# A change to a kernel

A Trainium2 kernel in Tile for eight cores. Each change is traced through the code before it is run; then its result is given, and at the end why.

## The reference

~~~python
import numpy as np
import jax
import jax.numpy as jnp
def _softmax(x, axis=-1):
    return jax.nn.softmax(x, axis=axis)
def _gelu(x):
    return jax.nn.gelu(x, approximate=True)
def _silu(x):
    return jax.nn.silu(x)
def _sigmoid(x):
    return jax.nn.sigmoid(x)
def _layernorm(x, axis=-1, eps=1e-05):
    m = jnp.mean(x, axis=axis, keepdims=True)
    v = jnp.var(x, axis=axis, keepdims=True)
    return (x - m) / jnp.sqrt(v + eps)
def _scatter_add(tgt, idx, src, axis=0):
    return tgt.at[idx].add(src)
def _segment_sum(src, seg, n):
    return jax.ops.segment_sum(src, seg, n)
kernel_name = 'mk_seq_postln_d1_jaxref_r8_803af0'
def setup_float32(seed: int=0):
    np.random.seed(seed)
    _w = jnp.asarray
    def _L0_attn_setup():
        import jax, jax.numpy as jnp
        import numpy as np
        NUM_HEADS = 16
        HIDDEN = 128
        HEAD_DIM = HIDDEN // NUM_HEADS
        def _rope_cos_sin(S, head_dim):
            inv = 1.0 / 10000.0 ** (jnp.arange(0, head_dim, 2, dtype=jnp.float32) / head_dim)
            t = jnp.arange(S, dtype=jnp.float32)
            ang = jnp.outer(t, inv)
            return (jnp.cos(ang), jnp.sin(ang))
        def _apply_rope(x, cos, sin):
            B, S, nh, hd = x.shape
            xr = x[..., 0::2]
            xi = x[..., 1::2]
            c = cos[None, :, None, :]
            s = sin[None, :, None, :]
            or_ = xr * c - xi * s
            oi_ = xr * s + xi * c
            return jnp.stack([or_, oi_], axis=-1).reshape(B, S, nh, hd)
        key = jax.random.key(0)
        k1, k2, k3, k4, k5 = jax.random.split(key, 5)
        std = 1.0 / np.sqrt(HIDDEN)
        return {'x': jax.random.normal(k1, (2, 256, HIDDEN), dtype=jnp.float32), 'wq': jax.random.normal(k2, (HIDDEN, HIDDEN), dtype=jnp.float32) * std, 'wk': jax.random.normal(k3, (HIDDEN, HIDDEN), dtype=jnp.float32) * std, 'wv': jax.random.normal(k4, (HIDDEN, HIDDEN), dtype=jnp.float32) * std, 'wo': jax.random.normal(k5, (HIDDEN, HIDDEN), dtype=jnp.float32) * std}
    _L0_attn_in = _L0_attn_setup()
    def _L0_ffn_setup():
        import jax, jax.numpy as jnp
        import numpy as np
        key = jax.random.key(0)
        kx, kw = jax.random.split(key)
        x = jax.random.normal(kx, (32, 512, 128), dtype=jnp.float32)
        weight = jax.random.normal(kw, (128, 128), dtype=jnp.float32) * 0.01
        return {'x': x, 'weight': weight}
    _L0_ffn_in = _L0_ffn_setup()
    _d = {'L0_attn_x': _L0_attn_in['x'], 'L0_attn_wq': _L0_attn_in['wq'], 'L0_attn_wk': _L0_attn_in['wk'], 'L0_attn_wv': _L0_attn_in['wv'], 'L0_attn_wo': _L0_attn_in['wo'], 'L0_ffn_weight': _L0_ffn_in['weight']}
    _x0 = _d['L0_attn_x']
    _d['L0_attn_x'] = jax.random.normal(jax.random.fold_in(jax.random.key(0), 1), (16, 512, 128), dtype=_x0.dtype)
    del _x0
    return _d
def reference_float32(L0_attn_x, L0_attn_wq, L0_attn_wk, L0_attn_wv, L0_attn_wo, L0_ffn_weight):
    def _L0_attn_ref(x, wq, wk, wv, wo):
        import jax, jax.numpy as jnp
        import numpy as np
        NUM_HEADS = 16
        HIDDEN = 128
        HEAD_DIM = HIDDEN // NUM_HEADS
        def _rope_cos_sin(S, head_dim):
            inv = 1.0 / 10000.0 ** (jnp.arange(0, head_dim, 2, dtype=jnp.float32) / head_dim)
            t = jnp.arange(S, dtype=jnp.float32)
            ang = jnp.outer(t, inv)
            return (jnp.cos(ang), jnp.sin(ang))
        def _apply_rope(x, cos, sin):
            B, S, nh, hd = x.shape
            xr = x[..., 0::2]
            xi = x[..., 1::2]
            c = cos[None, :, None, :]
            s = sin[None, :, None, :]
            or_ = xr * c - xi * s
            oi_ = xr * s + xi * c
            return jnp.stack([or_, oi_], axis=-1).reshape(B, S, nh, hd)
        B, S, H = x.shape
        nh, hd = (NUM_HEADS, HEAD_DIM)
        xq = jnp.einsum('bsh,oh->bso', x, wq).reshape(B, S, nh, hd)
        xk = jnp.einsum('bsh,oh->bso', x, wk).reshape(B, S, nh, hd)
        xv = jnp.einsum('bsh,oh->bso', x, wv).reshape(B, S, nh, hd)
        cos, sin = _rope_cos_sin(S, hd)
        xq = _apply_rope(xq.astype(jnp.float32), cos, sin).astype(x.dtype)
        xk = _apply_rope(xk.astype(jnp.float32), cos, sin).astype(x.dtype)
        scores = jnp.einsum('bqhd,bkhd->bhqk', xq, xk) / np.sqrt(hd)
        probs = jax.nn.softmax(scores.astype(jnp.float32), axis=-1).astype(xq.dtype)
        out = jnp.einsum('bhqk,bkhd->bqhd', probs, xv).reshape(B, S, nh * hd)
        return jnp.einsum('bso,ho->bsh', out, wo)
    def _L0_ffn_ref(x, weight):
        import jax, jax.numpy as jnp
        import numpy as np
        b_weight = jnp.sign(weight)
        return jnp.einsum('bsi,oi->bso', x, b_weight)
    x = L0_attn_x
    x = _layernorm(x + _L0_attn_ref(x, L0_attn_wq, L0_attn_wk, L0_attn_wv, L0_attn_wo), axis=-1)
    x = _layernorm(x + _L0_ffn_ref(x, L0_ffn_weight), axis=-1)
    return x
_drawn_inputs = setup_float32
def setup_float32(seed=0):
    import zlib
    import numpy as np
    out = dict(_drawn_inputs(seed))
    spreads = {}
    factors = {}
    for name, (base, spread) in spreads.items():
        noise = np.random.default_rng([zlib.crc32(name.encode()), seed]).standard_normal(out[name].shape)
        drawn = base * np.exp(spread * noise) if base else spread * noise
        out[name] = jnp.asarray(drawn.astype(out[name].dtype))
    for name, factor in factors.items():
        out[name] = (out[name] * factor).astype(out[name].dtype)
    return out
def setup_inputs():
    return {k: jnp.asarray(v).astype(jnp.bfloat16) for k, v in setup_float32(0).items()}
def reference(**inputs):
    out = reference_float32(**{k: v.astype(jnp.float32) for k, v in inputs.items()})
    return jax.tree.map(lambda v: v.astype(jnp.bfloat16), out)
~~~

## The kernel

This version passes the check below. Lines that stand in the diff are not repeated here, as marked.

~~~python
import ml_dtypes
import numpy as np
import concourse.bass as bass
# ... lines 4 to 261 stand in the diff
~~~

## The check

Each version is built for the chip and then run in the instruction-level simulator with its race detector on. The run must end, and the outputs must be finite and agree with the reference within bounds. A version can fail by a data race, a semaphore race, a deadlock, NaN or inf, wrong values, a read of memory that it has not written, or a refusal by the build. The simulator fills memory that was never written with NaN and refuses most reads of bytes that still belong to an earlier tile. Tile gives a tile its slot at its first write; tiles of one tag take their slots in the order in which the code first writes them, while other ready work may be reordered; a deadlock over slots is found when the kernel is built.

## Change 1, to the kernel above

~~~diff
--- before.py
+++ after.py
@@ -4,258 +4,393 @@
 from concourse import mybir
 F32 = mybir.dt.float32
 BF16 = mybir.dt.bfloat16
+I32 = mybir.dt.int32
 ALU = mybir.AluOpType
 ACTF = mybir.ActivationFunctionType
+AX = mybir.AxisListType
+ENG = mybir.EngineType
 S = 512
 H = 128
 NH = 16
 HD = 8
 EPS = 1e-5
-QB = 256
-NBLK = 4
-BANKS = 32
 GRP = 3
+BLOCKS = [(0, 0, 256), (0, 256, 256), (1, 0, 256), (1, 256, 128), (1, 384, 128)]
+GUARD_G = 8
+LIMIT = 70.0
 def input_shard_spec():
     return {"L0_attn_x": (("core_a", "core_b", "hbm"), None, None)}
 def _consts():
-    ident = np.eye(128, dtype=np.float32)
-    swap = np.zeros((128, 128), np.float32)
-    for j in range(128):
-        swap[j ^ 1, j] = 1.0
-    cen = ident - 1.0 / 128.0
-    sel = np.zeros((128, 4, 128), np.float32)
-    for j in range(4):
-        for a in range(4):
-            sel[32 * j + a, a, :] = 1.0
     o = np.arange(128)
     inv = 1.0 / 10000.0 ** (np.arange(0, HD, 2, dtype=np.float32) / HD)
     ang = np.outer(inv[(o % HD) // 2], np.arange(S, dtype=np.float32))
     cos = np.cos(ang)
     sin = np.sin(ang) * np.where(o % 2 == 0, -1.0, 1.0)[:, None]
     kmask = np.zeros((128, 4), np.float32)
+    hsum = np.zeros((128, NH), np.float32)
     for r in range(128):
         kmask[r, (r % 32) // 8] = 1.0
-    a = np.concatenate([ident, swap, kmask, cen], axis=1)
-    b = np.concatenate([cos, sin], axis=1)
-    c = sel.reshape(128, 512)
-    bf = lambda v: np.ascontiguousarray(v.astype(ml_dtypes.bfloat16))
-    return bf(a), bf(b), bf(c)
+        hsum[r, r // 8] = 1.0
+    bf = lambda v: np.ascontiguousarray(np.concatenate(v, axis=1).astype(ml_dtypes.bfloat16))
+    return bf([cos[:, :256], sin[:, :256], kmask, hsum]), bf([cos[:, 256:], sin[:, 256:]])
 def kernel(tc, ins, outs):
     nc = tc.nc
     x, wq, wk, wv, wo, wf = (ins[k] for k in ("L0_attn_x", "L0_attn_wq", "L0_attn_wk", "L0_attn_wv", "L0_attn_wo", "L0_ffn_weight"))
     out = outs[0]
-    ca, cb, ccst = _consts()
-    ca_d = nc.inline_tensor(ca, "cst_a")
-    cb_d = nc.inline_tensor(cb, "cst_b")
-    cc_d = nc.inline_tensor(ccst, "cst_c")
+    c0, c1 = _consts()
+    c0_d = nc.inline_tensor(c0, "cst_0")
+    c1_d = nc.inline_tensor(c1, "cst_1")
+    scale = float(1.0 / np.sqrt(HD))
     with (
         tc.sbuf_pool(name="cst", bufs=1) as cst,
         tc.sbuf_pool(name="work", bufs=2) as work,
-        tc.sbuf_pool(name="pp", bufs=6) as pp,
+        tc.sbuf_pool(name="pp", bufs=GUARD_G + 6) as pp,
         tc.psum_pool(name="ps", bufs=2) as ps,
         tc.psum_pool(name="pacc", bufs=1) as pacc,
         tc.psum_pool(name="pm", bufs=1) as pm,
+        tc.manual_schedule(engines={ENG.PE, ENG.Activation, ENG.DVE, ENG.SP}),
     ):
-        ca_t = cst.tile([128, ca.shape[1]], BF16, name="ca_t")
-        cb_t = cst.tile([128, 2, S], BF16, name="cb_t")
-        sel_t = cst.tile([128, 4, 128], BF16, name="sel_t")
+        c0_t = cst.tile([128, c0.shape[1]], BF16, name="c0_t")
+        c1_t = cst.tile([128, c1.shape[1]], BF16, name="c1_t")
         w_t = {n: cst.tile([128, 128], BF16, name=f"w_{n}") for n in ("q", "k", "v", "o", "f")}
         x_t = cst.tile([128, 2, 4, H], BF16, name="x_t")
-        nc.sync.dma_start(out=w_t["q"][:], in_=wq[:, :])
-        nc.scalar.dma_start(out=ca_t[:], in_=ca_d[:, :])
         nc.sync.dma_start(out=x_t[:, 0], in_=x[0].rearrange("(p t) h -> p t h", t=4))
         nc.scalar.dma_start(out=w_t["k"][:], in_=wk[:, :])
-        nc.sync.dma_start(out=cb_t[:], in_=cb_d[:, :].rearrange("p (c s) -> p c s", c=2))
-        nc.scalar.dma_start(out=w_t["v"][:], in_=wv[:, :])
-        nc.sync.dma_start(out=sel_t[:], in_=cc_d[:, :].rearrange("p (c s) -> p c s", c=4))
+        nc.sync.dma_start(out=w_t["q"][:], in_=wq[:, :])
+        nc.scalar.dma_start(out=c0_t[:], in_=c0_d[:, :])
+        nc.sync.dma_start(out=w_t["v"][:], in_=wv[:, :])
+        nc.sync.dma_start(out=c1_t[:], in_=c1_d[:, :])
         nc.sync.dma_start(out=x_t[:, 1], in_=x[1].rearrange("(p t) h -> p t h", t=4))
         nc.sync.dma_start(out=w_t["o"][:], in_=wo[:, :])
         nc.sync.dma_start(out=w_t["f"][:], in_=wf[:, :])
-        ident = ca_t[:, 0:128]
-        swap = ca_t[:, 128:256]
-        kmask = ca_t[:, 256:260]
-        cen = ca_t[:, 260:388]
-        negm = cst.tile([128, 2, S], BF16, name="negm")
+        tabs = [[c0_t[:, 0:256], c0_t[:, 256:512]], [c1_t[:, 0:256], c1_t[:, 256:512]]]
+        kmask = c0_t[:, 512:516]
+        hsum = c0_t[:, 516:532]
+        ident_t = cst.tile([128, 128], BF16, name="ident_t")
+        swap_t = cst.tile([128, 128], BF16, name="swap_t")
+        ones_t = cst.tile([128, 128], BF16, name="ones_t")
+        warm = cst.tile([128, 1], BF16, name="warm")
+        nhalf = cst.tile([128, 2], F32, name="nhalf")
         vpad = cst.tile([128, 2, 4, NH, 32], BF16, name="vpad")
-        nc.gpsimd.memset(negm[:], 0.0)
-        nc.gpsimd.memset(vpad[:, 0], 0.0)
-        nc.gpsimd.memset(vpad[:, 1], 0.0)
+        onT_slow = cst.tile([128, 2, S], BF16, name="onT_slow")
+        ident, swap = ident_t[:], swap_t[:]
+        nc.gpsimd.memset(ones_t[:], 1.0)
+        nc.gpsimd.affine_select(out=ident_t[:], in_=ones_t[:], compare_op=ALU.is_equal, fill=0.0, base=0, pattern=[[-1, 128]], channel_multiplier=1)
+        nc.vector.memset(warm[:], 0.0)
+        nc.scalar.activation(warm[:], warm[:], ACTF.Exp)
+        iv = ident_t[:].rearrange("p (i two) -> p i two", two=2)
+        sv = swap_t[:].rearrange("p (i two) -> p i two", two=2)
+        nc.vector.tensor_copy(out=sv[:, :, 0], in_=iv[:, :, 1])
+        nc.vector.tensor_copy(out=sv[:, :, 1], in_=iv[:, :, 0])
+        nc.gpsimd.memset(nhalf[:], -0.5)
         vp = vpad[:].rearrange("p b k (g i) c -> p (b k) g i c", i=2)
-        nc.gpsimd.memset(vp[:, :, :, 0, 16:17], 1.0)
-        nc.gpsimd.memset(vp[:, :, :, 1, 24:25], 1.0)
+        for b in range(2):
+            nc.gpsimd.memset(vpad[:, b], 0.0)
+            nc.gpsimd.memset(vp[:, 4 * b:4 * b + 4, :, 0, 16:17], 1.0)
+            nc.gpsimd.memset(vp[:, 4 * b:4 * b + 4, :, 1, 24:25], 1.0)
+        nc.gpsimd.memset(onT_slow[:], 0.0)
         wT = cst.tile([128, 5, 128], BF16, name="wT")
         xT = cst.tile([128, 2, S], BF16, name="xT")
         st = ps.tile([128, GRP, 1024], BF16, name="st", tag="S")
-        for n, (w, m) in enumerate((("q", ident), ("q", swap), ("k", ident), ("k", swap))):
-            nc.tensor.transpose(st[:, 0, n * 128:(n + 1) * 128], w_t[w][:], m)
         for t in range(4):
             nc.tensor.transpose(st[:, 1, t * 128:(t + 1) * 128], x_t[:, 0, t], ident)
-        nc.tensor.transpose(st[:, 2, 0:128], w_t["v"][:], ident)
-        nc.scalar.copy(out=wT[:, 0:4], in_=st[:, 0, 0:512].rearrange("p (n c) -> p n c", n=4))
-        nc.vector.tensor_copy(out=xT[:, 0].rearrange("h (p t) -> h t p", t=4), in_=st[:, 1, 0:512].rearrange("h (t p) -> h t p", t=4))
-        nc.scalar.copy(out=wT[:, 4], in_=st[:, 2, 0:128])
+        for n, (w, m) in enumerate((("k", ident), ("k", swap), ("q", ident), ("q", swap))):
+            nc.tensor.transpose(st[:, (0, 0, 2, 2)[n], (n % 2) * 128:(n % 2 + 1) * 128], w_t[w][:], m)
+        def xT_half(b, hf, src):
+            nc.vector.tensor_copy(out=xT[:, b].rearrange("h (p t) -> h t p", t=4)[:, :, 64 * hf:64 * hf + 64], in_=src.rearrange("h (t p) -> h t p", t=4)[:, :, 64 * hf:64 * hf + 64])
+        xT_half(0, 0, st[:, 1, 0:512])
+        nc.scalar.copy(out=wT[:, 0:2], in_=st[:, 0, 0:256].rearrange("p (n c) -> p n c", n=2))
+        nc.scalar.copy(out=wT[:, 2:4], in_=st[:, 2, 0:256].rearrange("p (n c) -> p n c", n=2))
+        xT_half(0, 1, st[:, 1, 0:512])
         q_t = cst.tile([128, 2, S], BF16, name="q_t")
         k_t = cst.tile([128, 2, S], BF16, name="k_t")
         kz = cst.tile([128, 4, 2, S], BF16, name="kz")
-        cos, sin = cb_t[:, 0], cb_t[:, 1]
-        def rope(dst, pa, pb):
-            t1 = work.tile([128, S], BF16, name="t1")
-            t2 = work.tile([128, S], BF16, name="t2")
-            nc.vector.tensor_mul(t1[:], pa, cos)
-            nc.vector.tensor_mul(t2[:], pb, sin)
-            nc.vector.tensor_add(dst, t1[:], t2[:])
-        def vproj(b, pv):
-            for kt in range(4):
-                nc.tensor.matmul(pv[:, kt * 128:(kt + 1) * 128], lhsT=xT[:, b, kt * 128:(kt + 1) * 128], rhs=wT[:, 4], start=True, stop=True)
-            for kt in range(4):
-                for i in range(2):
-                    src = pv[:, kt * 128:(kt + 1) * 128].rearrange("p (g i d) -> p g i d", i=2, d=8)[:, :, i]
-                    dst = vpad[:, b, kt].rearrange("p (g i) c -> p g i c", i=2)[:, :, i, 8 * i:8 * i + 8]
-                    nc.vector.tensor_copy(out=dst, in_=src)
+        sq = cst.tile([128, 2, 2, S], BF16, name="sq")
+        def mask(b, hf, a):
+            sl = slice(hf * 256, hf * 256 + 256)
+            nc.vector.tensor_scalar(kz[:, a, b, sl], k_t[:, b, sl], kmask[:, a:a + 1], None, ALU.mult)
+        h0 = slice(0, 256)
         pj = ps.tile([128, GRP, S], F32, name="pj", tag="S")
         pk = pm.tile([128, S], F32, name="pk", tag="M")
-        nc.tensor.matmul(pj[:, 0], lhsT=wT[:, 2], rhs=xT[:, 0], start=True, stop=True)
-        nc.tensor.matmul(pj[:, 1], lhsT=wT[:, 3], rhs=xT[:, 0], start=True, stop=True)
-        nc.tensor.matmul(pj[:, 2], lhsT=wT[:, 0], rhs=xT[:, 0], start=True, stop=True)
-        nc.tensor.matmul(pk[:], lhsT=wT[:, 1], rhs=xT[:, 0], start=True, stop=True)
-        rope(k_t[:, 0], pj[:, 0], pj[:, 1])
-        nc.vector.tensor_scalar(kz[:, 0, 0], k_t[:, 0], kmask[:, 0:1], None, ALU.mult)
-        rope(q_t[:, 0], pj[:, 2], pk[:])
-        for a in range(1, 4):
-            nc.vector.tensor_scalar(kz[:, a, 0], k_t[:, 0], kmask[:, a:a + 1], None, ALU.mult)
-        pv = pm.tile([128, S], F32, name="pv", tag="M")
-        vproj(0, pv)
-        def late_setup():
-            xs = pm.tile([128, 1024], BF16, name="xs", tag="M")
-            for t in range(4):
-                nc.tensor.transpose(xs[:, t * 128:(t + 1) * 128], x_t[:, 1, t], ident)
-            nc.vector.tensor_copy(out=xT[:, 1].rearrange("h (p t) -> h t p", t=4), in_=xs[:, 0:512].rearrange("h (t p) -> h t p", t=4))
-            for dst, n in ((k_t, 2), (q_t, 0)):
-                t1 = work.tile([128, S], BF16, name="t1")
-                t2 = work.tile([128, S], BF16, name="t2")
-                for m, t, tab in ((n, t1, cos), (n + 1, t2, sin)):
-                    pa = pm.tile([128, S], F32, name="pa", tag="M")
-                    nc.tensor.matmul(pa[:], lhsT=wT[:, m], rhs=xT[:, 1], start=True, stop=True)
-                    nc.vector.tensor_mul(t[:], pa[:], tab)
-                nc.vector.tensor_add(dst[:, 1], t1[:], t2[:])
-            for a in range(4):
-                nc.vector.tensor_scalar(kz[:, a, 1], k_t[:, 1], kmask[:, a:a + 1], None, ALU.mult)
-            pv = pm.tile([128, S], F32, name="pv1", tag="M")
-            vproj(1, pv)
+        ev = work.tile([128, 2, 256], BF16, name="ev")
+        ta = work.tile([128, 2, 256], BF16, name="ta")
+        tb = work.tile([128, 2, 256], BF16, name="tb")
+        nc.tensor.matmul(pj[:, 0, 0:256], lhsT=wT[:, 0], rhs=xT[:, 0, h0], start=True, stop=True)
+        nc.tensor.matmul(pj[:, 1, 0:256], lhsT=wT[:, 1], rhs=xT[:, 0, h0], start=True, stop=True)
+        nc.tensor.matmul(pj[:, 2, 0:256], lhsT=wT[:, 2], rhs=xT[:, 0, h0], start=True, stop=True)
+        nc.tensor.matmul(pk[:, 0:256], lhsT=wT[:, 3], rhs=xT[:, 0, h0], start=True, stop=True)
+        nc.scalar.copy(out=ev[:, 0], in_=pj[:, 1, 0:256])
+        nc.scalar.copy(out=ev[:, 1], in_=pk[:, 0:256])
+        nc.vector.tensor_mul(ta[:, 0], pj[:, 0, 0:256], tabs[0][0])
+        nc.vector.tensor_mul(tb[:, 0], ev[:, 0], tabs[0][1])
+        nc.vector.tensor_mul(ta[:, 1], pj[:, 2, 0:256], tabs[0][0])
+        nc.vector.tensor_add(k_t[:, 0, h0], ta[:, 0], tb[:, 0])
+        nc.vector.tensor_mul(tb[:, 1], ev[:, 1], tabs[0][1])
+        mask(0, 0, 0)
+        nc.vector.tensor_add(q_t[:, 0, h0], ta[:, 1], tb[:, 1])
+        mask(0, 0, 1)
+        def rope_half(dst, n, b, hf):
+            sl = slice(hf * 256, hf * 256 + 256)
+            pa = pm.tile([128, 2, 256], F32, name="pa", tag="M")
+            for m in range(2):
+                nc.tensor.matmul(pa[:, m], lhsT=wT[:, n + m], rhs=xT[:, b, sl], start=True, stop=True, skip_group_check=True)
+            t1 = work.tile([128, 2, 256], BF16, name="t1")
+            for m in range(2):
+                nc.vector.tensor_mul(t1[:, m], pa[:, m], tabs[hf][m])
+            nc.vector.tensor_add(dst[:, b, sl], t1[:, 0], t1[:, 1])
+        def squares(b):
+            nc.gpsimd.tensor_tensor(out=sq[:, 0, b], in0=q_t[:, b], in1=q_t[:, b], op=ALU.mult)
+            nc.gpsimd.tensor_tensor(out=sq[:, 1, b], in0=k_t[:, b], in1=k_t[:, b], op=ALU.mult)
+        def wv_t():
+            t = pm.tile([128, 1024], BF16, name="wvp", tag="M")
+            nc.tensor.transpose(t[:, 0:128], w_t["v"][:], ident)
+            nc.vector.tensor_copy(out=wT[:, 4], in_=t[:, 0:128])
+        def x1_t():
+            t = pm.tile([128, 1024], BF16, name="xp", tag="M")
+            for i in range(4):
+                nc.tensor.transpose(t[:, i * 128:(i + 1) * 128], x_t[:, 1, i], ident)
+            xT_half(1, 0, t[:, 0:512])
+            xT_half(1, 1, t[:, 0:512])
+        def vproj(b):
+            pv = pm.tile([128, S], F32, name="pv", tag="M")
+            for kt in range(4):
+                nc.tensor.matmul(pv[:, kt * 128:(kt + 1) * 128], lhsT=xT[:, b, kt * 128:(kt + 1) * 128], rhs=wT[:, 4], start=True, stop=True, skip_group_check=True)
+            for i in range(2):
+                src = pv[:].rearrange("p (g i d) -> p g i d", i=2, d=8)[:, :, i]
+                dst = vpad[:, b].rearrange("p k (g i) c -> p (k g) i c", i=2)[:, :, i, 8 * i:8 * i + 8]
+                nc.vector.tensor_copy(out=dst, in_=src)
         r1 = cst.tile([128, 2, 128], BF16, name="r1")
         r2 = cst.tile([128, 2, 128], BF16, name="r2")
-        def ffn_setup():
+        mT = cst.tile([128, 128], BF16, name="mT")
+        def ffn_a():
             s1 = work.tile([128, 128], BF16, name="s1")
             s2 = work.tile([128, 128], BF16, name="s2")
-            mT = work.tile([128, 128], BF16, name="mT")
             nc.gpsimd.tensor_single_scalar(s1[:], w_t["f"][:], 0.0, ALU.is_gt)
             nc.gpsimd.tensor_single_scalar(s2[:], w_t["f"][:], 0.0, ALU.is_lt)
             nc.gpsimd.tensor_tensor(out=s1[:], in0=s1[:], in1=s2[:], op=ALU.subtract)
             nc.gpsimd.tensor_tensor(out=mT[:], in0=s1[:], in1=ident, op=ALU.add)
+        mm = cst.tile([128, 128], BF16, name="mm")
+        def ffn_b():
             pt = pm.tile([128, 1024], BF16, name="pt", tag="M")
             nc.tensor.transpose(pt[:, 0:128], mT[:], ident)
-            mm = work.tile([128, 128], BF16, name="mm")
             nc.vector.tensor_copy(out=mm[:], in_=pt[:, 0:128])
+            nc.vector.tensor_scalar(r1[:, 1], ident, -1.0 / 128.0, None, ALU.add)
+        def ffn_c():
             pg = pm.tile([128, S], F32, name="pg", tag="M")
-            nc.tensor.matmul(pg[:, 0:128], lhsT=cen, rhs=mm[:], start=True, stop=True)
+            nc.tensor.matmul(pg[:, 0:128], lhsT=r1[:, 1], rhs=mm[:], start=True, stop=True)
             nc.vector.tensor_copy(out=r1[:, 0], in_=pg[:, 0:128])
-            nc.vector.tensor_copy(out=r1[:, 1], in_=ident)
+        def ffn_d():
             ph = pm.tile([128, S], F32, name="ph", tag="M")
             nc.tensor.matmul(ph[:, 0:256], lhsT=w_t["o"][:], rhs=r1[:].rearrange("p a c -> p (a c)"), start=True, stop=True)
             nc.vector.tensor_copy(out=r2[:].rearrange("p a c -> p (a c)"), in_=ph[:, 0:256])
-        seq = [(blk, a, kp, j) for blk in range(NBLK) for a in range(4) for kp in range(2) for j in range(4)]
+        gst = {}
+        def guard_a():
+            pn = pm.tile([128, 2, 8, NH], F32, name="pn", tag="M")
+            for n in range(2):
+                for t in range(8):
+                    nc.tensor.matmul(pn[:, n, t], lhsT=sq[:, n, t // 4, (t % 4) * 128:(t % 4 + 1) * 128], rhs=hsum, start=True, stop=True, skip_group_check=True)
+            nm = work.tile([128, 2, NH], BF16, name="nm")
+            nc.vector.tensor_reduce(out=nm[:], in_=pn[:].rearrange("p n t h -> p n h t"), axis=AX.X, op=ALU.max)
+            gst["nm"] = nm
+        def guard_b():
+            pt = pm.tile([128, 2, 128], BF16, name="gt", tag="M")
+            for n in range(2):
+                nc.tensor.transpose(pt[0:NH, n], gst["nm"][:, n], ident)
+            m2 = work.tile([128, 2], F32, name="m2")
+            nc.vector.tensor_reduce(out=m2[0:NH], in_=pt[0:NH], axis=AX.X, op=ALU.max)
+            m1 = work.tile([128, 1], F32, name="m1")
+            big = work.tile([128, 1], BF16, name="big")
+            nc.vector.tensor_tensor(out=m1[0:NH], in0=m2[0:NH, 0:1], in1=m2[0:NH, 1:2], op=ALU.mult)
+            nc.vector.tensor_scalar(m1[0:NH], m1[0:NH], (LIMIT / scale) ** 2, None, ALU.is_le)
+            nc.vector.tensor_scalar(big[0:NH], m1[0:NH], -1.0, 1.0, ALU.mult, ALU.add)
+            gst["big"] = big
+        flag = cst.tile([1, 1], I32, name="flag")
+        def guard_c():
+            pf = pm.tile([128, S], F32, name="pf", tag="M")
+            nc.tensor.matmul(pf[0:1, 0:1], lhsT=gst["big"][0:NH], rhs=ones_t[0:NH, 0:1], start=True, stop=True)
+            nc.vector.tensor_copy(out=flag[:], in_=pf[0:1, 0:1])
+        def slow_softmax():
+            qs = cst.tile([128, 128], BF16, name="sl_q")
+            ks = cst.tile([128, 4, S], BF16, name="sl_k")
+            vs = cst.tile([128, 4, NH, 32], BF16, name="sl_v")
+            pq = cst.tile([128, S], BF16, name="sl_p")
+            pqT = cst.tile([128, 4, 128], BF16, name="sl_pT")
+            mx = cst.tile([128, 1], F32, name="sl_m")
+            sm = cst.tile([128, NH], F32, name="sl_s")
+            on = cst.tile([128, 128], BF16, name="sl_on")
+            with tc.For_i(0, 8, 1) as it:
+                qf = q_t[:].rearrange("p b s -> p (b s)")
+                nc.vector.tensor_copy(out=qs[:], in_=qf[:, bass.ds(it * 128, 128)])
+                bi = it // 4
+                nc.vector.tensor_copy(out=ks[:], in_=kz[:].rearrange("p a b s -> p b a s")[:, bass.ds(bi, 1)].rearrange("p b a s -> p (b a) s"))
+                nc.vector.tensor_copy(out=vs[:].rearrange("p k h c -> p (k h c)"), in_=vpad[:].rearrange("p b k h c -> p b (k h c)")[:, bass.ds(bi, 1)].rearrange("p b f -> p (b f)"))
+                av = pacc.tile([128, 128], F32, name="sl_av", tag="A")
+                for h in range(NH):
+                    j, a = h // 4, h % 4
+                    rows = slice(32 * j, 32 * j + 32)
+                    sp = ps.tile([128, GRP, 512], F32, name="sl_sp", tag="S")
+                    nc.tensor.matmul(sp[:, 0], lhsT=qs[rows, :], rhs=ks[rows, a], start=True, stop=True)
+                    nc.vector.tensor_reduce(out=mx[:], in_=sp[:, 0], axis=AX.X, op=ALU.max)
+                    nc.vector.tensor_scalar(mx[:], mx[:], -scale, None, ALU.mult)
+                    nc.scalar.activation(pq[:], sp[:, 0], ACTF.Exp, bias=mx[:], scale=scale, accum_out=sm[:, h:h + 1])
+                    pt = pm.tile([128, 4, 128], BF16, name="sl_pt", tag="M")
+                    for kt in range(4):
+                        nc.tensor.transpose(pt[:, kt], pq[:, kt * 128:(kt + 1) * 128], ident)
+                    nc.vector.tensor_copy(out=pqT[:], in_=pt[:])
+                    c = 8 * (a % 2)
+                    for kt in range(4):
+                        nc.tensor.matmul(av[:, 8 * h:8 * h + 8], lhsT=pqT[:, kt], rhs=vs[:, kt, h, c:c + 8], start=kt == 0, stop=kt == 3, skip_group_check=True)
+                nc.vector.reciprocal(sm[:], sm[:])
+                nc.vector.tensor_mul(on[:].rearrange("p (h d) -> p h d", d=8), av[:].rearrange("p (h d) -> p h d", d=8), sm[:].unsqueeze(2).to_broadcast([128, NH, 8]))
+                pt = pm.tile([128, 1024], BF16, name="sl_ot", tag="M")
+                nc.tensor.transpose(pt[:, 0:128], on[:], ident)
+                nc.vector.tensor_copy(out=onT_slow[:].rearrange("p b s -> p (b s)")[:, bass.ds(it * 128, 128)], in_=pt[:, 0:128])
+            nc.vector.memset(q_t[:], 0.0)
+            for p in ptiles.values():
+                nc.vector.memset(p[:], 1.0)
+            for b in range(2):
+                for i in range(2):
+                    nc.vector.memset(vpad[:, b].rearrange("p k (g i) c -> p (k g) i c", i=2)[:, :, i, 8 * i:8 * i + 8], 0.0)
+        def guard():
+            fv = nc.values_load(flag[0:1, 0:1], min_val=0, max_val=NH)
+            with tc.If(fv > 0):
+                slow_softmax()
+        seq = []
+        quads = []
+        for blk, (b, q0, qn) in enumerate(BLOCKS):
+            nk = 512 // qn
+            order = [(a, kp) for kp in range(4 // nk) for a in range(4)] if blk == 0 else [(a, kp) for a in range(4) for kp in range(4 // nk)]
+            for a, kp in order:
+                quads.append((blk, a, kp, len(seq)))
+                seq += [(blk, a, kp, j) for j in range(4)]
         groups = [seq[i:i + GRP] for i in range(0, len(seq), GRP)]
         ptiles = {}
         acc = {}
-        scale = float(1.0 / np.sqrt(HD))
         def scores(g):
             sp = ps.tile([128, GRP, 512], F32, name="sp", tag="S")
             p = pp.tile([128, GRP, 512], BF16, name="p", tag="P")
             grp = groups[g]
-            for c, (blk, a, kp, j) in enumerate(grp):
-                b, q0 = blk // 2, (blk % 2) * QB
-                rows = slice(32 * j, 32 * j + 32)
-                nc.tensor.matmul(sp[:, c].rearrange("p (k q) -> p k q", k=2), lhsT=sel_t[rows, a], rhs=negm[rows, b, q0:q0 + QB].unsqueeze(1).to_broadcast([32, 2, QB]), start=True, stop=False, skip_group_check=True)
-            for h in range(2):
+            for h in range(4):
                 for c, (blk, a, kp, j) in enumerate(grp):
-                    b, q0 = blk // 2, (blk % 2) * QB
+                    b, q0, qn = BLOCKS[blk]
+                    nk = 512 // qn
+                    if h >= nk:
+                        continue
                     rows = slice(32 * j, 32 * j + 32)
-                    kt = 2 * kp + h
-                    nc.tensor.matmul(sp[:, c, h * QB:(h + 1) * QB], lhsT=kz[rows, a, b, kt * 128:(kt + 1) * 128], rhs=q_t[rows, b, q0:q0 + QB], start=False, stop=True, skip_group_check=True)
+                    kt = nk * kp + h
+                    nc.tensor.matmul(sp[:, c, h * qn:(h + 1) * qn], lhsT=kz[rows, a, b, kt * 128:(kt + 1) * 128], rhs=q_t[rows, b, q0:q0 + qn], start=True, stop=True, skip_group_check=True)
             n = len(grp)
             nc.scalar.activation(p[:, 0:n], sp[:, 0:n], ACTF.Exp, scale=scale)
             ptiles[g] = p
-        def av(g):
-            p = ptiles.pop(g)
-            done = None
-            for h in range(2):
-                for c, (blk, a, kp, j) in enumerate(groups[g]):
-                    if blk not in acc:
-                        acc[blk] = pacc.tile([128, 2, QB], F32, name="acc", tag="A")
-                    b = blk // 2
-                    kt = 2 * kp + h
-                    nc.tensor.matmul(acc[blk][32 * j:32 * j + 32, a // 2], lhsT=vpad[:, b, kt, 4 * j + a], rhs=p[:, c, h * QB:(h + 1) * QB], start=(a % 2 == 0 and kt == 0), stop=(a % 2 == 1 and kt == 3), skip_group_check=True, tile_position=(0, 32 * j))
-                    if (a, kt, j) == (3, 3, 3):
-                        done = blk
-            if done is not None:
-                post(done)
-        def post(blk):
-            b, q0 = blk // 2, (blk % 2) * QB
-            av_s = work.tile([128, 2, QB], BF16, name="av_s")
-            for p in range(2):
-                nc.vector.tensor_copy(out=av_s[:, p], in_=acc[blk][:, p])
-            tok = pm.tile([128, 2, 2, 128], BF16, name="tok", tag="M")
-            for t in range(2):
+        later = []
+        def av(quad, g):
+            blk, a, kp, first = quad
+            b, q0, qn = BLOCKS[blk]
+            nk = 512 // qn
+            if blk not in acc:
+                acc[blk] = pacc.tile([128, 2, qn], F32, name="acc", tag="A")
+            for h in range(nk):
+                kt = nk * kp + h
+                for j in range(4):
+                    p = ptiles[(first + j) // GRP]
+                    nc.tensor.matmul(acc[blk][32 * j:32 * j + 32, a // 2], lhsT=vpad[:, b, kt, 4 * j + a], rhs=p[:, (first + j) % GRP, h * qn:(h + 1) * qn], start=(a % 2 == 0 and kt == 0), stop=(a % 2 == 1 and kt == 3), skip_group_check=True, tile_position=(0, 32 * j))
+            if quad is quads[-1] or quads[quads.index(quad) + 1][0] != blk:
+                post(blk, g)
+        def post(blk, g):
+            b, q0, qn = BLOCKS[blk]
+            T = qn // 128
+            last = blk == len(BLOCKS) - 1
+            av_s = work.tile([128, 2, qn], BF16, name="av_s")
+            tk = {}
+            def s_a():
                 for p in range(2):
-                    nc.tensor.transpose(tok[:, t, p], av_s[:, p, t::2], ident)
-            tv = tok[:].rearrange("q t p (j c) -> q (t p j) c", j=4)
-            rec = work.tile([128, 16, 2], F32, name="rec")
-            nc.vector.reciprocal(rec[:], tv[:, :, 16:32:8])
-            on = work.tile([128, 2, 4, 2, 2, 8], BF16, name="on")
-            for t in range(2):
-                for p in range(2):
-                    nc.vector.tensor_mul(on[:, t, :, p], tok[:, t, p].rearrange("q (j c) -> q j c", j=4)[:, :, 0:16].rearrange("q j (i d) -> q j i d", i=2), rec[:].rearrange("q (t p j) i -> q t p j i", t=2, p=2)[:, t, p].unsqueeze(3).to_broadcast([128, 4, 2, 8]))
-            onT_p = pm.tile([128, 2, 128], BF16, name="onT_p", tag="M")
-            for t in range(2):
-                nc.tensor.transpose(onT_p[:, t], on[:, t].rearrange("q j p i d -> q (j p i d)"), ident)
-            onT = work.tile([128, 2, 128], BF16, name="onT")
-            nc.vector.tensor_copy(out=onT[:], in_=onT_p[:])
-            u = pm.tile([128, 2, 2, 128], F32, name="u", tag="M")
-            for t in range(2):
-                o2 = u[:, t].rearrange("p a c -> p (a c)")
-                nc.tensor.matmul(o2, lhsT=xT[:, b, q0 + t:q0 + QB:2], rhs=r1[:].rearrange("p a c -> p (a c)"), start=True, stop=False, skip_group_check=True)
-                nc.tensor.matmul(o2, lhsT=onT[:, t], rhs=r2[:].rearrange("p a c -> p (a c)"), start=False, stop=True, skip_group_check=True)
-            st6 = work.tile([128, 4, 6], F32, name="st6")
-            mv = work.tile([128, 4, 2], F32, name="mv")
-            for n in range(4):
-                nc.vector.bn_stats(st6[:, n], u[:, n // 2, n % 2])
-            for n in range(4):
-                nc.vector.bn_aggr(mv[:, n], st6[:, n])
-            m4 = mv[:].rearrange("p (t a) s -> p t a s", a=2)
-            vv = work.tile([128, 2], F32, name="vv")
-            rs = work.tile([128, 2], F32, name="rs")
-            nc.vector.tensor_scalar(vv[:], m4[:, :, 1, 1], EPS, EPS, ALU.add, ALU.mult)
-            nc.vector.tensor_tensor(out=vv[:], in0=vv[:], in1=m4[:, :, 0, 1], op=ALU.add)
-            nc.scalar.activation(rs[:], vv[:], ACTF.Ln)
-            nc.scalar.activation(rs[:], rs[:], ACTF.Exp, scale=-0.5)
-            res = cst.tile([128, 2, 128], BF16, name=f"res{blk}")
-            for t in range(2):
-                nc.vector.tensor_scalar(res[:, t], u[:, t, 0], mv[:, 2 * t, 0:1], rs[:, t:t + 1], ALU.subtract, ALU.mult)
-            every = cst.tile([128, 8, 256], BF16, name=f"every{blk}")
-            with tc.collective(replica_groups=[list(range(8))], shared_outs=[every[:]], sems=1) as cc:
-                (recv,) = cc.sems
-                inc = cc.remote_dma_broadcast_einops(every[:], res[:].rearrange("p t c -> p (t c)"), remote_sem=recv, repeat="R p f -> S p R f")
-                cc.wait_inc(recv, inc, acquire=[every[:]])
-            ov = out.rearrange("(r b) (k p t) h -> b k p r (t h)", b=2, k=2, p=128)
-            nc.sync.dma_start(out=ov[b, q0 // QB], in_=every[:])
-        lag = 2
-        for g in range(len(groups)):
+                    nc.vector.tensor_copy(out=av_s[:, p], in_=acc[blk][:, p])
+            def s_b():
+                tok = pm.tile([128, T, 2, 128], BF16, name="tok", tag="M")
+                for t in range(T):
+                    for p in range(2):
+                        nc.tensor.transpose(tok[:, t, p], av_s[:, p, t::T], ident)
+                tv = tok[:].rearrange("q t p (j c) -> q (t p j) c", j=4)
+                rec = work.tile([128, 8 * T, 2], F32, name="rec")
+                nc.vector.reciprocal(rec[:], tv[:, :, 16:32:8])
+                on = work.tile([128, T, 4, 2, 2, 8], BF16, name="on")
+                for t in range(T):
+                    for p in range(2):
+                        nc.vector.tensor_mul(on[:, t, :, p], tok[:, t, p].rearrange("q (j c) -> q j c", j=4)[:, :, 0:16].rearrange("q j (i d) -> q j i d", i=2), rec[:].rearrange("q (t p j) i -> q t p j i", t=T, p=2)[:, t, p].unsqueeze(3).to_broadcast([128, 4, 2, 8]))
+                tk["on"] = on
+            def s_d():
+                onT_p = pm.tile([128, T, 128], BF16, name="onT_p", tag="M")
+                for t in range(T):
+                    nc.tensor.transpose(onT_p[:, t], tk["on"][:, t].rearrange("q j p i d -> q (j p i d)"), ident)
+                onT = work.tile([128, T, 128], BF16, name="onT")
+                nc.vector.tensor_tensor(out=onT[:], in0=onT_p[:], in1=onT_slow[:, b, q0:q0 + qn].rearrange("o (p t) -> o t p", t=T), op=ALU.add)
+                tk["onT"] = onT
+            def s_e():
+                u = pm.tile([128, T, 2, 128], F32, name="u", tag="M")
+                for t in range(T):
+                    o2 = u[:, t].rearrange("p a c -> p (a c)")
+                    nc.tensor.matmul(o2, lhsT=xT[:, b, q0 + t:q0 + qn:T], rhs=r1[:].rearrange("p a c -> p (a c)"), start=True, stop=False, skip_group_check=True)
+                    nc.tensor.matmul(o2, lhsT=tk["onT"][:, t], rhs=r2[:].rearrange("p a c -> p (a c)"), start=False, stop=True, skip_group_check=True)
+                st6 = work.tile([128, 2 * T, 6], F32, name="st6")
+                mv = work.tile([128, 2 * T, 2], F32, name="mv")
+                for n in range(2 * T):
+                    nc.vector.bn_stats(st6[:, n], u[:, n // 2, n % 2])
+                for n in range(2 * T):
+                    nc.vector.bn_aggr(mv[:, n], st6[:, n])
+                m4 = mv[:].rearrange("p (t a) s -> p t a s", a=2)
+                vv = work.tile([128, T], F32, name="vv")
+                rs = work.tile([128, T], F32, name="rs")
+                nc.vector.tensor_scalar(vv[:], m4[:, :, 1, 1], EPS, EPS, ALU.add, ALU.mult)
+                nc.vector.tensor_tensor(out=vv[:], in0=vv[:], in1=m4[:, :, 0, 1], op=ALU.add)
+                nc.gpsimd.tensor_tensor(out=rs[:], in0=vv[:], in1=nhalf[:, 0:T], op=ALU.pow)
+                tk["f"] = (u, mv, rs)
+            def s_f():
+                u, mv, rs = tk["f"]
+                res = cst.tile([128, T, 128], BF16, name=f"res{blk}")
+                for t in range(T):
+                    nc.vector.tensor_scalar(res[:, t], u[:, t, 0], mv[:, 2 * t, 0:1], rs[:, t:t + 1], ALU.subtract, ALU.mult)
+                every = cst.tile([128, 8, T * 128], BF16, name=f"every{blk}")
+                with tc.collective(replica_groups=[list(range(8))], shared_outs=[every[:]], sems=1) as cc:
+                    (recv,) = cc.sems
+                    inc = cc.remote_dma_broadcast_einops(every[:], res[:].rearrange("p t c -> p (t c)"), remote_sem=recv, repeat="R p f -> S p R f")
+                    cc.wait_inc(recv, inc, acquire=[every[:]])
+                ov = out.rearrange("(r b) s h -> b s r h", b=2)[b, q0:q0 + qn].rearrange("(p t) r h -> p r t h", t=T)
+                nc.sync.dma_start(out=ov, in_=every[:].rearrange("p r (t h) -> p r t h", t=T))
+            s_a()
+            for d, f in ((1, s_b), (2, s_d), (3, s_e), (4, s_f)):
+                later.append((g + d, f))
+        fills = {
+            0: [lambda: rope_half(k_t, 0, 0, 1), lambda: mask(0, 0, 2), lambda: mask(0, 0, 3)],
+            1: [lambda: [mask(0, 1, a) for a in range(4)], lambda: rope_half(q_t, 2, 0, 1), wv_t],
+            2: [x1_t, lambda: squares(0)],
+            3: [lambda: rope_half(k_t, 0, 1, 0), lambda: rope_half(k_t, 0, 1, 1)],
+            4: [lambda: rope_half(q_t, 2, 1, 0), lambda: rope_half(q_t, 2, 1, 1), lambda: squares(1)],
+            5: [lambda: vproj(0), lambda: [mask(1, h, a) for h in range(2) for a in range(4)]],
+            6: [lambda: vproj(1), ffn_a],
+            7: [guard_a],
+            8: [guard_b],
+            9: [guard_c],
+            13: [ffn_b],
+            14: [ffn_c],
+            15: [ffn_d],
+        }
+        todo = list(quads)
+        G = len(groups)
+        for g in range(G):
             scores(g)
-            if g == 1:
-                late_setup()
-            if g == 4:
-                ffn_setup()
-            if g >= lag:
-                av(g - lag)
-        for g in range(len(groups) - lag, len(groups)):
-            av(g)
+            for f in fills.get(g, ()):
+                f()
+            if g == GUARD_G + 2:
+                guard()
+            for it in [i for i in later if i[0] <= g]:
+                later.remove(it)
+                it[1]()
+            if g >= GUARD_G + 2:
+                if todo and (todo[0][3] + 3) // GRP <= g - 2:
+                    av(todo.pop(0), g)
+        while todo:
+            av(todo.pop(0), G)
+            while later:
+                later.pop(0)[1]()
+        while later:
+            later.pop(0)[1]()
~~~

### Trace

1. Hunks in the diff's order.
 - Constants: `BLOCKS` gives five query blocks (four of 256 or two of 128), `sel_t` and `negm` go, tables `c0_t`, `c1_t` come.
 - Pools: `pp` gets 14 slots; `manual_schedule` covers PE, Activation, DVE and SP.
 - Setup: `ident_t`, `swap_t`, `nhalf`, `onT_slow` are built on chip; `st`, `pj` (tag S), `pk` (tag M).
 - Helpers: `rope_half`, `vproj`, `ffn_a..d`, `guard_a..c` (tag M), `slow_softmax` under `tc.If`.
 - Scores: the mask matmul goes and each score matmul becomes `start=True`.
 - `quads`: block 0 gets its own order of (a, kp); `av` now runs per quad from g = 10.
 - `post` is split into `s_a`, `s_b`, `s_d`, `s_e`, `s_f`; `rs` uses GpSimd `pow`.

2. On-chip constants. `affine_select` keeps `ones_t` where partition − column is 0, so `ident_t` is the identity. `swap_t` takes column 2i from 2i+1 and the reverse, which is the pair swap. Both are written before the first transpose. `kmask` sits at columns 512:516 and `hsum` at 516:532 of a 532-wide table, matching the concatenation. These close.

3. Are the key halves written before their first read? Block 0 order is kp outer, a inner. Groups of three: group 0 is a=0 j=0..2, group 2 ends with a=2 j=0, group 5 reaches kp=1. `mask(0,0,2)` and `mask(0,0,3)` are issued in fill 0; `mask(0,1,a)` and its `rope_half(k_t, 0, 0, 1)` in fills 1 and 0. Block 1 starts at group 10 and its query half comes from fill 1. Block 2 starts at seq 64, group 21, long after fill 5. Closed by the order of `fills`.

4. Score banks. For each slot c, `sp[:, c]` is one bank of 512 fp32. The two or four h pieces write disjoint columns, each `start=True` and never added to. Clearing bits leaves data alone, so this is harmless. Within one `sp` tile all writes to one bank come from one j, hence one row tile; neighbouring c use other banks. No row-tile conflict within a tile.

5. Slots of `pp`. `scores(14)` needs the slot of group 0, read by quad 0, which is issued at g=10. `scores(15)` needs group 1, read by quads 0 and 1, issued by g=11. Quads take four entries per trip against three added, so the reader stays ahead. PSUM holds 6 + 1 + 1 = 8 banks. No cycle shows here.

6. Tag M with one slot: `u` lives from `s_e` to `s_f`, one group later. Does another M tile get written between? Block 0 posts at g=17, so `s_e` is at 20 and `s_f` at 21; M fills end at 15. Block 1 posts at 25, block 2 at 33, block 3 at 39, and their stages do not overlap. Block 3's `s_f` falls in the tail, after `av` of quad 30, which uses tag A only. Closed.

7. Guard and slow path. `flag` comes from row sums of squares against (70·√8)², about 39200; the drawn q and k have norms of a few, so the branch is not taken. `guard()` at g=10 stands before the first `av`, and `sl_av` precedes `acc` in tag A. `onT_slow` is zeroed, so the add in `s_d` reads written bytes.

8. LayerNorm algebra. `r1[:, 1]` becomes identity minus 1/128, so `u[:, t, 1]` is the centred residual, whose variance is the one wanted. `r1[:, 0]` is that matrix times `mm`, as before. `pow` with −0.5 on SBUF operands replaces Ln then Exp. The values agree.

9. The accumulators. For block 0, `acc[blk] = pacc.tile([128, 2, qn], F32` with qn=256 is 512 fp32, 2048 bytes, exactly one bank: p=0 in columns 0..255, p=1 in columns 256..511. The flag is `start=(a % 2 == 0 and kt == 0)`. With the old order, all of a=0 and a=1 ended before a=2 opened. Is that still so for block 0? `order = [(a, kp) for kp in range(4 // nk) for a in range(4)] if blk == 0`, nk=2. The quads are (0,0),(1,0),(2,0),(3,0),(0,1),(1,1),(2,1),(3,1).

10. By hand, quadrant j. Quad (0,0), kt=0: start, clears the bank's bits, writes columns 0..255. kt=1 adds; quad (1,0) adds. Quad (2,0), kt=0: start on columns 256..511. The Trainium skill's PSUM page states that a first matmul clears bits over the whole 2 KiB bank in the quadrants written, not data, and that a later matmul without it overwrites where the bit is clear. So columns 0..255 now have clear bits. Quad (3,0) adds to p=1.

11. Quad (0,1), kt=2: start is False, columns 0..255, bits clear: it overwrites. The sums of keys 0..255 for a=0 and a=1 are lost, including the 1s columns that make the denominators (all 32 rows are written, since `vpad[:, b, kt, 4 * j + a]` is 32 wide). kt=3 and quad (1,1) then add. Quads (2,1) and (3,1) have kt≥2, so no further start; p=1 is complete.

12. Does anything mend it? No memset of `acc` and no other start follows; `skip_group_check=True` removes a group check. Blocks 1 to 4 keep a outer, so p=0 is closed before a=2 starts and they are right.

13. Size. Eight of sixteen heads, for queries 0..255 of batch 0 on each core, average over keys 256..511 only. Their denominators shrink alike, so the values stay finite. Averaging over half the keys shifts these heads by an amount comparable with the attention output itself. Against x of unit spread that is roughly five per cent of each such token, well above bf16 rounding, then carried through the sign matrix and the norm.

14. Ranking. The lost partial sums occur on every schedule, since PE writes land in issue order. No race, deadlock or unwritten read came up in the other steps. The forecast is finite but wrong values in block 0; the remaining doubt is how wide the bounds are.

Verdict before the run: it gives wrong values (chance of passing: 9 in 100).

### Result

The version gave wrong values.

~~~text
AssertionError: relative error 3.210132e-02 > 2e-2
assert 0.03210132018761248 < 0.02
~~~

## Trying a fix

Steps 9 to 11 already found this fault: in block 0 the start at a=2 clears the written-bits of p=0 before kt=2. The message's 3.210132e-02 against 2e-2 is that loss. A repair can clear each quadrant's bank once, keeping the new order.

~~~diff
--- before.py
+++ after.py
@@ -294,5 +294,5 @@
                 for j in range(4):
                     p = ptiles[(first + j) // GRP]
-                    nc.tensor.matmul(acc[blk][32 * j:32 * j + 32, a // 2], lhsT=vpad[:, b, kt, 4 * j + a], rhs=p[:, (first + j) % GRP, h * qn:(h + 1) * qn], start=(a % 2 == 0 and kt == 0), stop=(a % 2 == 1 and kt == 3), skip_group_check=True, tile_position=(0, 32 * j))
+                    nc.tensor.matmul(acc[blk][32 * j:32 * j + 32, a // 2], lhsT=vpad[:, b, kt, 4 * j + a], rhs=p[:, (first + j) % GRP, h * qn:(h + 1) * qn], start=(a == 0 and kt == 0), stop=(a % 2 == 1 and kt == 3), skip_group_check=True, tile_position=(0, 32 * j))
             if quad is quads[-1] or quads[quads.index(quad) + 1][0] != blk:
                 post(blk, g)
~~~

The a=0, kt=0 matmul comes first in every block, in both orders, and clears its quadrant's bank. At a=2, kt=0 the other columns still have clear bits, so that matmul overwrites; all later ones add. No instruction, tile or wait is added. The new dependence is on clear bits instead of a second start. The remaining doubt is whether the loss in block 0 accounts for all of the excess over 2e-2 or hid a smaller error. Chance of passing: 90 in 100.

The patched version passed the check.

The run confirms that one start per bank and quadrant, at a=0 and kt=0, brings the result within the bound. The patch cures the fault, adds no ordering and keeps block 0's kp-outer order. It gives up only the second start, so p=1 relies on the bits that the first start cleared. The run gives no error figure, so it does not show how much margin remains, and the patched version was not run on a chip.

## Why change 1 failed

The Trainium skill's PSUM page gives the deciding rule: a start clears the written-bits over the whole 2 KiB bank in each quadrant written, and a later matmul without start overwrites where the bit is clear. Before the change, `seq` with a outside kp protected the same `start` expression. A chip would give the same wrong sums without an error: the page measured the rule on trn2 (this kernel was not run there).

The trace in hindsight. Step 1 is false in one detail: `BLOCKS` holds three blocks of 256 queries and two of 128, not "four of 256 or two of 128"; no later step rests on it. Step 9 is too broad in one sentence: in the old order a=1 did not end everywhere before a=2 opened, since a group of three could hold j=3 of a=1 beside j=0 of a=2; it did end first within each quadrant, and that is all the rule needs. Otherwise steps 9 to 11 hold, and they decided the case. Recounted, these numbers hold too: eight heads (4j + a, a = 0 and 1), posts at g = 17, 25, 33 and 39, and a threshold of about 39200.

Two steps leaned on estimates: step 7 on the size of the drawn q and k, and step 13 on "roughly five per cent" per token. The failing run settled the doubt about the bounds. The patched version differs by the start flag alone and passed, which also fits the closures in steps 3 to 8.

To carry over. When a loop order over matmul accumulation groups changes, check for each PSUM bank and quadrant that no group issues its `start=True` while another group there has already written and still has matmuls without start to come, even if their columns are disjoint. A group that has not yet written may rely on that start, as p=1 does in the patch.
